# A change to a kernel

A Trainium2 kernel in raw Bass. Each change is traced through the code before it is run; then its result is given, and at the end why.

## The inputs

From the reference program:

~~~python
kernel_name = 'mk_xattn_seq_d4_seqx_r4_7d72c7'
~~~

The reference program's inputs, by name, type and shape:

~~~text
x: float32 [8, 256, 512]
ctx_2048: float32 [8, 256, 512]
mask_BxS2_bf1: bool [8, 256]
mask_1x1xSxS2_fc1: float32 [1, 1, 256, 256]
mask_Bx1xSxS2_ff1: float32 [8, 1, 256, 256]
L0_xattn_Wq: float32 [256, 256]
L0_xattn_Wk: float32 [256, 256]
L0_xattn_Wv: float32 [256, 256]
L0_xattn_Wo: float32 [256, 256]
L0_xattn_bo: float32 [256]
L1_xattn_ln1_w: float32 [512]
L1_xattn_ln1_b: float32 [512]
L1_xattn_q_w: float32 [512, 512]
L1_xattn_q_b: float32 [512]
L1_xattn_k_w: float32 [512, 512]
L1_xattn_k_b: float32 [512]
L1_xattn_v_w: float32 [512, 512]
L1_xattn_v_b: float32 [512]
L1_xattn_cproj_w: float32 [512, 512]
L1_xattn_cproj_b: float32 [512]
L1_xattn_ln2_w: float32 [512]
L1_xattn_ln2_b: float32 [512]
L1_xattn_fc_w: float32 [512, 2048]
L1_xattn_fc_b: float32 [2048]
L1_xattn_proj_w: float32 [2048, 512]
L1_xattn_proj_b: float32 [512]
L2_xattn_Wqkv0: float32 [3072, 256]
L2_xattn_Wqkv1: float32 [3072, 256]
L2_xattn_Winj0: float32 [3072, 256]
L2_xattn_Winj1: float32 [3072, 256]
L2_xattn_Wo: float32 [256, 1024]
L2_xattn_bo: float32 [256]
L2_xattn_r_w_bias: float32 [16, 64]
L3_xattn_ln1_s: float32 [512]
L3_xattn_ln1_b: float32 [512]
L3_xattn_w_qkv: float32 [512, 1536]
L3_xattn_b_qkv: float32 [1536]
L3_xattn_w_ao: float32 [512, 512]
L3_xattn_b_ao: float32 [512]
L3_xattn_ln2_s: float32 [512]
L3_xattn_ln2_b: float32 [512]
L3_xattn_w_q: float32 [512, 512]
L3_xattn_b_q: float32 [512]
L3_xattn_w_kv: float32 [512, 1024]
L3_xattn_b_kv: float32 [1024]
L3_xattn_w_co: float32 [512, 512]
L3_xattn_b_co: float32 [512]
L3_xattn_ln3_s: float32 [512]
L3_xattn_ln3_b: float32 [512]
L3_xattn_w1: float32 [512, 2048]
L3_xattn_b1: float32 [2048]
L3_xattn_w2: float32 [2048, 512]
L3_xattn_b2: float32 [512]
~~~

## The kernel

This version passes the check below. Parts that the changes do not touch are left out, as marked.

~~~python
from contextlib import ExitStack
import concourse.bass as bass
from concourse import mybir
from concourse.alu_op_type import AluOpType as ALU
F32 = mybir.dt.float32
F32R = mybir.dt.float32r
ACT = mybir.ActivationFunctionType
AX = mybir.AxisListType
P = 128
NB = 8
ROWS = 256
COLS = 512
BANK = 512
EPS = 1e-5
KEY_MASKED = -3.0e38
# ... lines 16 to 21 stand in the diff
def wait(eng, count, b, k, back=0):
# ... lines 23 to 28 stand in the diff
        run(b, False, False)
    run(NB, False, True)
def raw(ap):
    return ap.bitcast(F32)
# ... lines 33 to 36 left out
def attention_stage(nc, name, x_in, x_out, kv_in, weights, cols, ident_dram, *, head_dim, queries,
                    keys, halves=1, norm=False, self_kv=False, kv_also_q=False, key_mask=None,
                    fixed_mask=None, score_mask=None, channel_out=False, v_row=None, out_row=None,
                    norm_out=False, res_in=None):
    cols_dram, at_col, n_cols = cols
    NG = weights["o"].shape[0] // P
    CH = NG * P
    OW = weights["o"].shape[1]
    G = P // head_dim
    H = NG * G
    NI = queries // P
    NJ = keys // P
    II = BANK // keys
    SPG = NI // II
    QW = II * P
    UPG = SPG * G
    U = UPG * NG
    S = SPG * NG
# ... lines 55 to 57 left out
    VN = min(CH, BANK)
    NV = NJ * (CH // VN)
    KX = 4 if norm else 2
    KC = 0 if self_kv else kv_in.shape[1] // P
    scale = float(head_dim) ** -0.5
    from_x = [("x", k) for k in range(KX)]
    from_c = [("c", k) for k in range(KC)]
# ... lines 65 to 119 stand in the diff
            return ctx.enter_context(nc.sbuf_tensor(f"{name}_{what}", shape, dt))
        def pair(what, shape):
            return sb(what + "_high", shape, F32R), sb(what + "_low", shape, F32R)
        sems = []
        def sem(what):
            sems.append(nc.alloc_semaphore(f"{name}_{what}"))
            return sems[-1]
        def count(what, per):
            return Count(sem(what), per)
# ... lines 129 to 134 left out
        res = sb("res", [P, 2, COLS])
        if norm:
# ... lines 137 to 139 left out
            stats = sb("stats", [P, 2, 6])
            mean_var = sb("mean_var", [P, 2, 2])
            std = sb("std", [P, 2])
            rstd = sb("rstd", [P, 2])
        else:
            x2 = pair("x", [P, 2, COLS])
        if not self_kv:
            c_raw = sb("c_raw", [P, KC, keys])
            c2 = pair("c", [P, KC, keys])
        q_flat = sb("q_flat", [P, queries])
        q_part = sb("q_part", [P, queries], F32R)
# ... lines 151 to 159 stand in the diff
        inv_cols = sb("inv_cols", [P, QW])
        mixed32 = sb("mixed32", [P, 2, QW])
        mixed2 = pair("mixed", [P, NG, queries])
        y_sb = sb("y", [P, 2, COLS])
# ... lines 164 to 169 left out
        if key_mask is not None:
            mask_next = sb("mask_next", [P, keys], key_mask.dtype)
            mask_add = sb("mask_add", [P, 1, keys])
        elif masked:
            mask_mul = sb("mask_mul", [P, II, keys])
            mask_add = sb("mask_add", [P, II, keys])
# ... lines 176 to 189 stand in the diff
        ps_score = [ps(f"score{i}", [P, BANK]) for i in range(2)]
        ps_turn = [ps(f"turn{i}", [P, BANK]) for i in range(2)]
        ps_mix = [ps(f"mix{i}", [P, 2, BANK // 2]) for i in range(2)]
        w_loaded = [sem(f"weights_loaded{i}") for i in range(STAGING)]
        consts_in, x_loaded, c_loaded = sem("consts_in"), sem("x_loaded"), sem("c_loaded")
        res_loaded, mask_loaded = sem("res_loaded"), sem("mask_loaded")
        stored, setup = sem("stored"), sem("setup")
        passed_dve, passed_pool, passed_sp = sem("passed_dve"), sem("passed_pool"), sem("passed_sp")
        w_high, w_low = sem("weights_high"), sem("weights_low")
        in_ready = count("projected", len(in_items))
        scored, turned_ready, mix_ready = count("scored", U), count("turned", U), count("mixed", S + 2)
        stat_ready = count("stat_ready", 2)
        in_act, in_dve = count("in_taken_act", NG), count("in_taken_dve", len(in_dve_items))
        kept_act, kept_dve = count("turned_kept_act", U // 2), count("turned_kept_dve", U // 2)
        mix_taken, stat_taken = count("mix_taken", S + 2), count("stat_taken", 2)
        exped, maxed, inv_ready = count("exped", U), count("maxed", U), count("inverted", S)
        k_high, q_padded = count("k_high", NG), count("q_padded", NG)
# ... lines 207 to 212 left out
        sq_ready, std_n_ready, normed_out = count("squares", 1), count("std_n", 1), count("normed_out", 1)
        dve_chain = count("dve_chain", (2 if norm else 0) + 2 * S + (1 if norm_out else 0)
                          + (0 if not masked else U if key_mask is not None else 2 * U))
        pool_chain = count("pool_chain", 2 * NG + (1 if key_mask is not None else 0))
        n_setup = 2 + (1 if norm_out else 0) + (1 if HPT > 1 else 0) + (1 if fixed_mask is not None else 0)
        n_consts = 3 + (v_row is not None) + (out_row is not None) + (fixed_mask is not None)
        y_done, y_signals = (normed_out, 1) if norm_out else (mix_taken, S + 2)
        x_src = x_in.rearrange("b (k p) l -> b p k l", p=P)
        r_src = (x_in if res_in is None else res_in).rearrange("b (k p) l -> b p k l", p=P)
        y_dst = x_out.rearrange("b (k p) l -> b p k l", p=P)
# ... lines 223 to 229 stand in the diff
        for g in range(NG):
            pieces.append(("o", g, weights["o"][g * P:(g + 1) * P, :]))
        def pieces_through(which):
            return max(n for n, (kind, _, _) in enumerate(pieces) if kind == which) + 1
        def steps(first, last):
            for x, (kind, i, back) in enumerate(plan):
                if not (first and back) and not (last and not back):
                    yield x, kind, i, back
        with nc.Block() as block:
            @block.sync
            def _(sp):
                sp.dma_start(x_raw[:, :, :], x_src[0]).then_inc(x_loaded, 16)
                if not self_kv:
                    sp.dma_start(c_raw[:, :, :], c_src[0]).then_inc(c_loaded, 16)
                sp.dma_start(head_mask[:, :], weights["head_mask"]).then_inc(consts_in, 16)
                sp.dma_start(col[:, :], cols_dram).then_inc(consts_in, 16)
                sp.dma_start(ident[:, :], ident_dram).then_inc(consts_in, 16)
                if v_row is not None:
                    sp.dma_start(v_bias[:, :], v_row.partition_broadcast(P)).then_inc(consts_in, 16)
                if out_row is not None:
# ... lines 250 to 267 stand in the diff
                    else:
                        wait(sp, x_low, b, 0)
                    sp.dma_start(x_raw[:, :, :], x_src[b]).then_inc(x_loaded, 16)
                    if not self_kv:
                        wait(sp, c_low, b, 0)
                        sp.dma_start(c_raw[:, :, :], c_src[b]).then_inc(c_loaded, 16)
                    if key_mask is not None or score_mask is not None:
                        wait(sp, mask_ready, b, 0)
                        sp.sem_inc(passed_sp, 1)
                        mask_load(b)
                    wait(sp, y_done, b, y_signals, back=1)
                    sp.dma_start(y_dst[b - 1], y_sb[:, :, :]).then_inc(stored, 16)
                    sp.dma_start(res[:, :, :], r_src[b]).then_inc(res_loaded, 16)
                wait(sp, y_done, NB, y_signals, back=1)
                sp.dma_start(y_dst[NB - 1], y_sb[:, :, :]).then_inc(stored, 16)
                sp.wait_ge(stored, 16 * NB + 16)
            @block.gpsimd
            def _(pool):
                nc.gpsimd.memset(eps_col[:, :], EPS).then_inc(setup, 1)
# ... lines 287 to 291 left out
                nc.gpsimd.tensor_scalar(q_bias[:, :], col[:, at_col["q"]:at_col["q"] + NG], scale, 1.0,
                                        ALU.mult, ALU.mult).then_inc(setup, 1)
# ... lines 294 to 310 stand in the diff
                            for h in range(G):
                                nc.gpsimd.tensor_scalar(q2[0][:, i % 2, h, :], flat, head_mask[:, h:h + 1], 1.0,
                                                        ALU.mult, ALU.mult)
                            linked(nc.gpsimd.tensor_tensor(q_part[:, :], flat, raw(q_part[:, :]), ALU.subtract))
                            for h in range(G):
                                ins = nc.gpsimd.tensor_scalar(q2[1][:, i % 2, h, :], raw(q_part[:, :]),
                                                              head_mask[:, h:h + 1], 1.0, ALU.mult, ALU.mult)
                            ins.then_inc(q_padded.sem, 1)
                        elif kind == "mask" and (key_mask is not None or score_mask is not None):
                            pool.wait_ge(mask_loaded, 16 * b + 16)
                            wait(pool, maxed, b, 0)
                            pool.sem_inc(passed_pool, 1)
                            if key_mask is not None:
                                linked(nc.gpsimd.tensor_copy(mask_add[:, 0, :], mask_next[:, :]))
                                nc.gpsimd.tensor_scalar(mask_add[:, 0, :], mask_add[:, 0, :], -KEY_MASKED,
                                                        KEY_MASKED, ALU.mult, ALU.add).then_inc(mask_ready.sem, 1)
                            else:
                                nc.gpsimd.tensor_scalar(mask_mul[:, :, :], mask_next[:, :, :], 1.0, 1.0,
                                                        ALU.mult, ALU.mult)
                                nc.gpsimd.tensor_scalar(mask_add[:, :, :], mask_next[:, :, :], 10000.0, -10000.0,
                                                        ALU.mult, ALU.add).then_inc(mask_ready.sem, 1)
                        elif kind == "res" and out_row is not None:
                            pool.wait_ge(res_loaded, 16 * b + 16)
                            pool.sem_inc(passed_pool, 1)
# ... lines 335 to 358 stand in the diff
                        elif kind == "xsplit":
                            wait(act, in_dve, b, in_dve_items.index(("turnx", i)) + 1)
                            wait(act, in_ready, b, 0)
# ... lines 362 to 386 stand in the diff
                            wait(act, turned_ready, b, i + 1, back)
                            wait(act, mix_ready, b, i // G - 1, back)
                            nc.scalar.activation(turned[:, (i // G) % 2, i % G, :], ps_turn[i % 2][:, :], ACT.Copy
                                                 ).then_inc(kept_act.sem, 1)
                        elif kind == "keep":
                            g, st = divmod(i, SPG)
                            wait(act, mix_taken, b, i + 1, back)
                            nc.scalar.activation(mixed2[0][:, g, st * QW:(st + 1) * QW], mixed32[:, i % 2, :],
                                                 ACT.Copy).then_inc(mixed_high.sem, 1)
                        elif kind == "stat" and i == 0:
# ... lines 397 to 426 stand in the diff
                            wait(dve, high, b, 1)
                            nc.vector.tensor_tensor(dst[1][:, :, :], src[:, :, :], raw(dst[0][:, :, :]), ALU.subtract
                                                    ).then_inc(low.sem, 1)
                        elif kind == "stats":
# ... lines 431 to 443 stand in the diff
                            ins.then_inc(xn_ready.sem, 1)
                        elif kind == "turnx":
                            wait(dve, in_ready, b, in_items.index((kind, i)) + 1)
# ... lines 447 to 452 left out
                        elif kind == "xsplit":
                            wait(dve, x_high, b, i + 1)
                            nc.vector.tensor_tensor(x2[1][:, 2 * i:2 * i + 2, :], xt32[:, 2 * i:2 * i + 2, :],
# ... lines 456 to 462 stand in the diff
                                                           ALU.subtract).then_inc(in_dve.sem, 1)
                        elif kind == "v":
                            j, o = i % NJ, i // NJ
                            wait(dve, in_ready, b, in_items.index((kind, i)) + 1)
                            wait(dve, mix_ready, b, -2)
                            src = ps_in[bank_of[x]][:, 0:VN]
                            if HPT > 1:
                                wide = TW // HPT
                                dst = v_sb[:, j, :].rearrange("p (t e w) -> p t e w", e=HPT, w=TW)
                                sv = src.rearrange("p (t e w) -> p t e w", e=HPT, w=wide)
# ... lines 473 to 477 left out
                            else:
                                ins = nc.vector.tensor_copy(v_sb[:, j, o * VN:(o + 1) * VN], src)
                            ins.then_inc(in_dve.sem, 1)
                        elif kind == "score":
# ... lines 482 to 505 stand in the diff
                                wait(dve, turned_ready, b, i + 1, back)
                                wait(dve, mix_ready, b, i // G - 1, back)
                                nc.vector.tensor_copy(turned[:, (i // G) % 2, i % G, :], ps_turn[i % 2][:, :]
                                                      ).then_inc(kept_dve.sem, 1)
                            if i % G == G - 1:
# ... lines 511 to 524 stand in the diff
                        elif kind == "keep":
                            g, st = divmod(i, SPG)
                            at = slice(st * QW, (st + 1) * QW)
                            wait(dve, mixed_high, b, i + 1, back)
                            nc.vector.tensor_tensor(mixed2[1][:, g, at], mixed32[:, i % 2, :],
                                                    raw(mixed2[0][:, g, at]), ALU.subtract).then_inc(mixed_low.sem, 1)
                        elif kind == "out":
                            wait(dve, mix_ready, b, S + i + 1, back)
                            ps_out = ps_mix[i % 2][:, :, :].rearrange("p a n -> p (a n)")
                            if i == 0:
                                if out_row is not None:
                                    wait(dve, res_ready, b, 1, back)
                                else:
                                    dve.wait_ge(res_loaded, b * 16)
                                dve.wait_ge(stored, b * 16)
# ... lines 540 to 547 left out
                        elif kind == "stat" and i == 0:
                            wait(dve, stat_ready, b, 1, back)
                            for t in range(2):
                                ins = nc.vector.tensor_tensor(res[:, t, :], res[:, t, :], ps_in[bank_of[x]][:, :],
                                                              ALU.subtract)
# ... lines 553 to 565 stand in the diff
                iterations(dve, run)
            @block.tensor
            def _(pe):
                pe.wait_ge(consts_in, 16 * n_consts)
                pe.wait_ge(setup, n_setup)
                def bank_free(x, b, first, last):
# ... lines 572 to 579 left out
                    elif kind == "q":
                        wait(pe, in_act, b, i + 1, back)
# ... lines 582 to 586 left out
                def run(b, first, last):
                    seen = set()
                    def have(kinds):
                        for kind, _ in kinds:
                            if kind not in seen:
                                seen.add(kind)
                                wait(pe, x_low if kind == "x" else c_low, b, NXS if kind == "x" else 1)
                    def weights_split(which):
                        if first and which not in seen:
                            seen.add(which)
                            pe.wait_ge(w_low, pieces_through(which))
                    for x, kind, i, back in steps(first, last):
# ... lines 599 to 601 left out
                        if kind == "turnx":
# ... lines 603 to 605 left out
                                    a = (k % 2) * ROWS + t * P
                                    ins = nc.tensor.transpose(bank[:, a:a + P], xn[:, t, k * P:(k + 1) * P], ident[:, :])
# ... lines 608 to 615 stand in the diff
                                for m, s in enumerate(srcs):
                                    wb = h * len(srcs) + m
# ... lines 618 to 621 left out
                            ins.then_inc(in_ready.sem, 1)
                        elif kind == "v":
# ... lines 624 to 632 left out
                            ins.then_inc(in_ready.sem, 1)
                        elif kind == "score":
                            g, r = divmod(i, UPG)
                            st, h = divmod(r, G)
# ... lines 637 to 643 stand in the diff
                                              [part[:, g % 2, h, a:a + P] for part in q2],
                                              [part[:, g % 2, :] for part in k2], True, True)
                            ins.then_inc(scored.sem, 1)
                        elif kind == "turn":
                            wait(pe, exped, b, i + 1, back)
                            wait(pe, kept_act if i % 2 == 0 else kept_dve, b, i // 2, back)
                            for t in range(II):
# ... lines 651 to 657 stand in the diff
                            g, st = divmod(i, SPG)
                            wait(pe, inv_ready, b, i + 1, back)
                            wait(pe, mix_taken, b, i - 1, back)
                            wait(pe, kept_act, b, (i + 1) * G // 2, back)
                            wait(pe, kept_dve, b, (i + 1) * G // 2, back)
                            if i == 0:
                                wait(pe, in_dve, b, in_dve_items.index(("v", NV - 1)) + 1, back)
# ... lines 665 to 691 left out
                        elif kind == "stat" and i < 2:
# ... lines 693 to 696 left out
                            src = res if i == 0 else sq
# ... lines 698 to 708 left out
def mlp_stage(nc, name, x_in, x_out, w_up, w_down, out_row, cols, ident_dram):
# ... lines 710 to 713 left out
    plan, banks = [], []
# ... lines 715 to 723 left out
    NP = len(banks)
    act_items = [p for p in range(NP) if banks[p] == "act"]
    dve_items = [p for p in range(NP) if banks[p] == "dve"]
    with ExitStack() as ctx:
        def sb(what, shape, dt=F32):
            return ctx.enter_context(nc.sbuf_tensor(f"{name}_{what}", shape, dt))
        sems = []
        def sem(what):
            sems.append(nc.alloc_semaphore(f"{name}_{what}"))
# ... lines 733 to 739 left out
        res = sb("res", [P, 2, COLS])
# ... lines 741 to 743 left out
        y_sb = sb("y", [P, 2, COLS])
        stats = sb("stats", [P, 2, 6])
        mean_var = sb("mean_var", [P, 2, 2])
        std = sb("std", [P, 2])
        rstd = sb("rstd", [P, 2])
# ... lines 749 to 753 left out
        res_loaded = sem("res_loaded")
        stored = sem("stored")
# ... lines 756 to 758 left out
        chain = sem("dve_chain")
# ... lines 760 to 768 left out
        with nc.Block() as block:
# ... lines 770 to 858 left out
            def _(pe):
# ... lines 860 to 862 left out
                with pe.Fori(0, NB) as b:
                    for kind, i, p in plan:
                        q = p - NBANK
                        items, c = (act_items, took_act) if banks[q % NP] == "act" else (dve_items, took_dve)
# ... lines 867 to 938 left out
def layout(i):
# ... lines 940 to 944 left out
    def turned(m):
# ... lines 946 to 988 left out
~~~

## The check

Each version is built for the chip and then run in the instruction-level simulator with its race detector on. The run must end, and the outputs must be finite and agree with the reference within bounds. A version can fail by a data race, a semaphore race, a deadlock, NaN or inf, wrong values, a read of memory that it has not written, or a refusal by the build. The simulator fills memory that was never written with NaN and refuses most reads of bytes that still belong to an earlier tile.

## Change 1, to the kernel above

~~~diff
--- before.py
+++ after.py
@@ -16,6 +16,8 @@
 LOWEST = -3.4e38
 TURN_LAG = 2
 MIX_LAG = 4
+SLOTS = 4
+STAT_AT = (7, 9, 11, 13)
 class Count:
     def __init__(self, sem, per):
         self.sem, self.per = sem, per
@@ -23,6 +25,10 @@
     value = b * count.per + (k - back * count.per)
     if not (isinstance(value, int) and value <= 0):
         eng.wait_ge(count.sem, value)
+def chain_value(b, count, done, chained):
+    if "first" not in chained:
+        return done
+    return b * count.per + (done + chained["first"] - count.per)
 def iterations(eng, run):
     run(0, True, False)
     with eng.Fori(1, NB) as b:
@@ -65,55 +71,61 @@
     q_from = from_x + (from_c if kv_also_q else [])
     kv_from = q_from if (self_kv or kv_also_q) else from_c
     masked = key_mask is not None or fixed_mask is not None or score_mask is not None
+    BACK = UPG if UPG > 2 * MIX_LAG - 1 else 2 * UPG
+    first_back = U - BACK
+    aside = {}
+    def put(p, *items):
+        aside.setdefault(p, []).extend(items)
+    if norm:
+        put(-BACK, ("stats", 0))
+        put(-BACK + 1, ("root", 0))
+        if not self_kv:
+            put(-BACK + 2, ("split", "c"))
+        put(-BACK + 2, ("norm", 0))
+        put(-BACK + 3, ("turnx", 0), ("turnx", 1))
+        put(-BACK + 4, ("xsplit", 0), ("xsplit", 1))
+        put(-BACK + 5, ("q", 0))
+    else:
+        q_at = -max(2 * G, 5)
+        put(q_at - 3, ("split", "x"))
+        put(q_at - 2, ("split", "c"))
+        put(q_at, ("q", 0))
+    put(-2, ("k", 0))
+    for i in range(NV):
+        put(MIX_LAG - 1 + i * G // NV, ("v", i))
+    put(first_back - 1, ("res", 0))
     plan = []
-    fill = {}
-    if self_kv or kv_also_q:
-        fill = {0: [("stats", 0)] if norm else [("split", "x"), ("split", "c")],
-                1: [("norm", 0), ("turnx", 0), ("turnx", 1), ("xsplit", 0), ("xsplit", 1)] if norm else [],
-                3: [("q", 0)]}
-    else:
-        fill = {0: [("split", "c")] + ([("stats", 0)] if norm else [("split", "x")]),
-                1: [("norm", 0)] if norm else [],
-                2: [("turnx", 0), ("turnx", 1), ("xsplit", 0), ("xsplit", 1)] if norm else [],
-                3: [("q", 0)]}
-    first = U - UPG
-    for j in range(UPG + MIX_LAG + 2):
-        if j < UPG:
-            plan.append(("score", first + j, 1))
-        plan += [(kind, i, 0) for kind, i in fill.get(j, [])]
-        if j - TURN_LAG < UPG:
-            plan.append(("turn", first + j - TURN_LAG, 1))
-        if j == UPG:
+    for p in range(-BACK, first_back):
+        def at_unit(kind, x, per=1):
+            total = U // per
+            return (kind, x % total, 1 if x < 0 else 0)
+        n = p % U
+        g, r = divmod(n, UPG)
+        if r == 0 and g + 1 < NG:
+            plan.append(("q", g + 1, int(p < 0)))
+        if p == 0:
             plan.append(("mask", 0, 0))
-            plan.append(("k", 0, 0))
-        m = first + j - MIX_LAG
-        if m < U and m % G == G - 1:
-            plan.append(("mix", m // G, 1))
-        if m <= U and m % G == 0:
-            plan.append(("keep", m // G - 1, 1))
-    plan += [("v", i, 0) for i in range(NV)]
-    plan += [("out", 0, 1), ("out", 1, 1), ("res", 0, 0)]
-    for n in range(first):
-        g, r = divmod(n, UPG)
-        if r == 0:
-            plan.append(("q", g + 1, 0))
-        plan.append(("score", n, 0))
-        if r == 0:
-            plan.append(("k", g + 1, 0))
-        if n >= TURN_LAG:
-            plan.append(("turn", n - TURN_LAG, 0))
-        if norm_out and n in (1, 4, 7):
-            plan.append(("stat", (1, 4, 7).index(n), 1))
-        m = n - MIX_LAG
-        if m >= 0 and m % G == G - 1:
-            plan.append(("mix", m // G, 0))
-        if m > 0 and m % G == 0:
-            plan.append(("keep", m // G - 1, 0))
+        plan.append(at_unit("score", p))
+        if r == 0 and g + 1 < NG:
+            plan.append(("k", g + 1, int(p < 0)))
+        before = [item for item in aside.get(p, []) if item[0] != "v"]
+        plan += [(kind, i, 0) for kind, i in before]
+        plan.append(at_unit("turn", p - TURN_LAG))
+        m = p - MIX_LAG
+        if m % G == 0:
+            plan.append(at_unit("keep", m // G - 1, G))
+        if p in (MIX_LAG, MIX_LAG + max(1, G // 2)):
+            plan.append(("out", int(p > MIX_LAG), 1))
+        if m % G == G - 1:
+            plan.append(at_unit("mix", m // G, G))
+        plan += [(kind, i, 0) for kind, i in aside.get(p, []) if kind == "v"]
+        if norm_out and p in STAT_AT:
+            plan.append(("stat", STAT_AT.index(p), 1))
     bank_users = [x for x, (kind, i, _) in enumerate(plan)
                   if kind in ("q", "k", "v", "turnx") or (kind == "stat" and i < 2)]
     assert len(bank_users) % 2 == 0
     bank_of = {x: n % 2 for n, x in enumerate(bank_users)}
-    in_items = [plan[x][:2] for x in bank_users if plan[x][0] != "stat"]
+    in_items = [plan[x][:2] for back in (0, 1) for x in bank_users if plan[x][0] != "stat" and plan[x][2] == back]
     in_dve_items = [it for it in in_items if it[0] != "q"]
     with ExitStack() as ctx:
         def sb(what, shape, dt=F32):
@@ -151,9 +163,9 @@
         q2 = pair("q", [P, 2, G, queries])
         k2 = pair("k", [P, 2, keys])
         v_sb = sb("v", [P, NJ, H * TW if HPT > 1 else CH])
-        probs = sb("probs", [P, 3, BANK])
+        probs = sb("probs", [P, SLOTS, BANK])
         turned = sb("turned", [P, 2, G, BANK])
-        neg_max = sb("neg_max", [P, 4, II])
+        neg_max = sb("neg_max", [P, SLOTS, II])
         row_sum = sb("row_sum", [P, 2, II, G])
         inv_sum = sb("inv_sum", [P, 2, II, G])
         inv_wide = sb("inv_wide", [P, 2, II, P])
@@ -176,14 +188,15 @@
             if score_mask is not None:
                 mask_next = sb("mask_next", [P, II, keys])
         if masked:
-            s_masked = sb("s_masked", [P, 3, BANK])
-            row_max = sb("row_max", [P, 4, II])
+            s_masked = sb("s_masked", [P, SLOTS, BANK])
+            row_max = sb("row_max", [P, SLOTS, II])
         if norm_out:
             ones = sb("ones", [P, P])
             sq = y_sb
-            std_n = sb("std_n", [P, COLS])
-        STAGING = 4
-        stage_of = turned[:, :, :, :].rearrange("p a g n -> p (a g) n")
+            rstd_n = y_sb[:, 1, :]
+        staging = ([turned[:, a, g, :] for a in range(2) for g in range(2)] + [probs[:, a, :] for a in range(2)]
+                   + [y_sb[:, a, :] for a in range(2)])
+        STAGING = len(staging)
         def ps(what, shape):
             return ctx.enter_context(nc.psum_tensor(f"{name}_{what}", shape, F32))
         ps_in = [ps(f"in{i}", [P, BANK]) for i in range(2)]
@@ -223,7 +236,7 @@
         if not self_kv:
             c_src = kv_in.rearrange("b (k p) l -> b p k l", p=P)
         pieces = []
-        for which, n_from in (("k", len(kv_from)), ("q", len(q_from)), ("v", len(kv_from))):
+        for which, n_from in (("q", len(q_from)), ("k", len(kv_from)), ("v", len(kv_from))):
             for h in range(halves):
                 for i in range(n_from):
                     pieces.append((which, h * n_from + i, weights[which][h][i]))
@@ -250,18 +263,19 @@
                     sp.dma_start(o_bias[:, :], out_row.partition_broadcast(P)).then_inc(consts_in, 16)
                 if fixed_mask is not None:
                     sp.dma_start(mask_mul[:, :, :], fixed_mask).then_inc(consts_in, 16)
-                for n, (which, block_i, src) in enumerate(pieces):
-                    if n >= STAGING:
-                        sp.wait_ge(w_low, n - STAGING + 1)
-                    sp.dma_start(stage_of[:, n % STAGING, 0:src.shape[1]], src).then_inc(w_loaded[n % STAGING], 16)
-                sp.sem_inc(stored, 16)
                 def mask_load(b):
                     if key_mask is not None:
                         sp.dma_start(mask_next[:, :], key_mask[b].partition_broadcast(P)).then_inc(mask_loaded, 16)
                     elif score_mask is not None:
                         sp.dma_start(mask_next[:, :, :], score_mask(b)).then_inc(mask_loaded, 16)
-                mask_load(0)
-                sp.dma_start(res[:, :, :], r_src[0]).then_inc(res_loaded, 16)
+                for n, (which, block_i, src) in enumerate(pieces):
+                    if n == pieces_through("k"):
+                        mask_load(0)
+                        sp.dma_start(res[:, :, :], r_src[0]).then_inc(res_loaded, 16)
+                    if n >= STAGING:
+                        sp.wait_ge(w_low, n - STAGING + 1)
+                    sp.dma_start(staging[n % STAGING][:, 0:src.shape[1]], src).then_inc(w_loaded[n % STAGING], 16)
+                sp.sem_inc(stored, 16)
                 with sp.Fori(1, NB) as b:
                     if norm:
                         wait(sp, xn_ready, b, 0)
@@ -294,17 +308,18 @@
                 if fixed_mask is not None:
                     nc.gpsimd.tensor_scalar(mask_add[:, :, :], mask_mul[:, :, :], 10000.0, -10000.0,
                                             ALU.mult, ALU.add).then_inc(setup, 1)
+                chained = {}
                 def run(b, first, last):
-                    link = [0]
+                    done = [0]
                     def linked(ins):
-                        link[0] += 1
+                        done[0] += 1
                         ins.then_inc(pool_chain.sem, 1)
-                        wait(pool, pool_chain, b, link[0])
+                        pool.wait_ge(pool_chain.sem, chain_value(b, pool_chain, done[0], chained))
                         pool.sem_inc(passed_pool, 1)
                     for _, kind, i, back in steps(first, last):
                         if kind == "q":
-                            wait(pool, in_act, b, i + 1)
-                            wait(pool, scored, b, (i - 1) * UPG)
+                            wait(pool, in_act, b, i + 1, back)
+                            wait(pool, scored, b, (i - 1) * UPG, back)
                             pool.sem_inc(passed_pool, 1)
                             flat = q_flat[:, :]
                             linked(nc.gpsimd.tensor_scalar(q_part[:, :], flat, 1.0, 1.0, ALU.mult, ALU.mult))
@@ -335,24 +350,32 @@
                             for t in range(2):
                                 ins = nc.gpsimd.tensor_tensor(res[:, t, :], res[:, t, :], o_bias[:, :], ALU.add)
                             ins.then_inc(res_ready.sem, 1)
+                    if first:
+                        chained["first"] = done[0]
                 iterations(pool, run)
             @block.scalar
             def _(act):
-                for n, (which, i, src) in enumerate(pieces):
-                    act.wait_ge(w_loaded[n % STAGING], 16 * (n // STAGING + 1))
-                    nc.scalar.activation(w[which][0][:, i, :], stage_of[:, n % STAGING, 0:src.shape[1]], ACT.Copy
-                                         ).then_inc(w_high, 1)
+                split_until = [0]
+                def split_weights(which):
+                    for n in range(split_until[0], pieces_through(which)):
+                        kind, i, src = pieces[n]
+                        act.wait_ge(w_loaded[n % STAGING], 16 * (n // STAGING + 1))
+                        nc.scalar.activation(w[kind][0][:, i, :], staging[n % STAGING][:, 0:src.shape[1]], ACT.Copy
+                                             ).then_inc(w_high, 1)
+                        split_until[0] = n + 1
                 act.wait_ge(consts_in, 16 * n_consts)
                 act.wait_ge(setup, n_setup)
                 def run(b, first, last):
                     for x, kind, i, back in steps(first, last):
+                        if first and kind in ("q", "k", "score"):
+                            split_weights("o" if kind == "score" else kind)
                         if kind == "split":
                             src, dst, loaded, high = ((x_raw, x2, x_loaded, x_high) if i == "x"
                                                       else (c_raw, c2, c_loaded, c_high))
                             act.wait_ge(loaded, 16 * b + 16)
                             wait(act, in_ready, b, 0)
                             nc.scalar.activation(dst[0][:, :, :], src[:, :, :], ACT.Copy).then_inc(high.sem, 1)
-                        elif kind == "norm":
+                        elif kind == "root":
                             wait(act, mv_ready, b, 1)
                             nc.scalar.activation(std[:, :], mean_var[:, :, 1], ACT.Sqrt, bias=eps_col[:, 0:1]
                                                  ).then_inc(std_ready.sem, 1)
@@ -362,25 +385,25 @@
                             nc.scalar.activation(x2[0][:, 2 * i:2 * i + 2, :], xt32[:, 2 * i:2 * i + 2, :], ACT.Copy
                                                  ).then_inc(x_high.sem, 1)
                         elif kind == "q":
-                            wait(act, in_ready, b, in_items.index((kind, i)) + 1)
-                            wait(act, q_padded, b, i)
+                            wait(act, in_ready, b, in_items.index((kind, i)) + 1, back)
+                            wait(act, q_padded, b, i, back)
                             nc.scalar.activation(q_flat[:, :], ps_in[bank_of[x]][:, 0:queries], ACT.Identity,
                                                  bias=q_bias[:, i:i + 1], scale=scale).then_inc(in_act.sem, 1)
                         elif kind == "k":
-                            wait(act, in_ready, b, in_items.index((kind, i)) + 1)
-                            wait(act, scored, b, (i - 1) * UPG)
+                            wait(act, in_ready, b, in_items.index((kind, i)) + 1, back)
+                            wait(act, scored, b, (i - 1) * UPG, back)
                             c = at_col["k"] + i
                             nc.scalar.activation(k2[0][:, i % 2, :], ps_in[bank_of[x]][:, 0:keys], ACT.Identity,
                                                  bias=col[:, c:c + 1]).then_inc(k_high.sem, 1)
                         elif kind == "score":
                             wait(act, maxed, b, i + 1, back)
-                            wait(act, turned_ready, b, i - 2, back)
+                            wait(act, turned_ready, b, i + 1 - SLOTS, back)
                             wait(act, inv_ready, b, i // G - 1, back)
-                            src = s_masked[:, i % 3, :] if masked else ps_score[i % 2][:, :]
+                            src = s_masked[:, i % SLOTS, :] if masked else ps_score[i % 2][:, :]
                             for t in range(II):
                                 ins = nc.scalar.activation(
-                                    probs[:, i % 3, t * keys:(t + 1) * keys], src[:, t * keys:(t + 1) * keys],
-                                    ACT.Exp, bias=neg_max[:, i % 4, t:t + 1],
+                                    probs[:, i % SLOTS, t * keys:(t + 1) * keys], src[:, t * keys:(t + 1) * keys],
+                                    ACT.Exp, bias=neg_max[:, i % SLOTS, t:t + 1],
                                     accum_out=row_sum[:, (i // G) % 2, t, i % G:i % G + 1])
                             ins.then_inc(exped.sem, 1)
                         elif kind == "turn" and i % 2 == 0:
@@ -397,30 +420,34 @@
                             act.wait_ge(stored, b * 16)
                             wait(act, stat_taken, b, 1, back)
                             nc.scalar.activation(sq[:, :, :], res[:, :, :], ACT.Square).then_inc(sq_ready.sem, 1)
-                        elif kind == "stat" and i == 1:
+                        elif kind == "stat" and i == 2:
                             wait(act, stat_taken, b, 2, back)
-                            nc.scalar.activation(std_n[:, :], std_n[:, :], ACT.Sqrt).then_inc(std_n_ready.sem, 1)
+                            nc.scalar.activation(rstd_n, rstd_n, ACT.Sqrt).then_inc(std_n_ready.sem, 1)
                 iterations(act, run)
             @block.vector
             def _(dve):
-                for n, (which, i, src) in enumerate(pieces):
-                    dve.wait_ge(w_high, n + 1)
-                    nc.vector.tensor_tensor(w[which][1][:, i, :], stage_of[:, n % STAGING, 0:src.shape[1]],
-                                            raw(w[which][0][:, i, :]), ALU.subtract).then_inc(w_low, 1)
+                split_until = [0]
+                def split_weights(which):
+                    for n in range(split_until[0], pieces_through(which)):
+                        kind, i, src = pieces[n]
+                        dve.wait_ge(w_high, n + 1)
+                        nc.vector.tensor_tensor(w[kind][1][:, i, :], staging[n % STAGING][:, 0:src.shape[1]],
+                                                raw(w[kind][0][:, i, :]), ALU.subtract).then_inc(w_low, 1)
+                        split_until[0] = n + 1
                 dve.wait_ge(consts_in, 16 * n_consts)
                 dve.wait_ge(setup, n_setup)
                 chained = {}
                 def run(b, first, last):
                     done = [0]
-                    def linked(ins, back, apart=False):
+                    def linked(ins, apart=False):
                         done[0] += 1
                         ins.then_inc(dve_chain.sem, 1)
-                        left = chained.get("first", 0)
-                        value = done[0] if first else b * dve_chain.per + (done[0] + left - dve_chain.per)
-                        dve.wait_ge(dve_chain.sem, value)
+                        dve.wait_ge(dve_chain.sem, chain_value(b, dve_chain, done[0], chained))
                         if apart:
                             dve.sem_inc(passed_dve, 1)
                     for x, kind, i, back in steps(first, last):
+                        if first and kind in ("q", "k", "score"):
+                            split_weights("o" if kind == "score" else kind)
                         if kind == "split":
                             src, dst, high, low = ((x_raw, x2, x_high, x_low) if i == "x"
                                                    else (c_raw, c2, c_high, c_low))
@@ -431,13 +458,13 @@
                             dve.wait_ge(x_loaded, 16 * b + 16)
                             for t in range(2):
                                 ins = nc.vector.bn_stats(stats[:, t, :], x_raw[:, t, :])
-                            linked(ins, back, apart=True)
+                            linked(ins, apart=True)
                             for t in range(2):
                                 ins = nc.vector.bn_aggr(mean_var[:, t, :], stats[:, t, :])
                             ins.then_inc(mv_ready.sem, 1)
                         elif kind == "norm":
                             wait(dve, std_ready, b, 1)
-                            linked(nc.vector.reciprocal(rstd[:, :], std[:, :]), back)
+                            linked(nc.vector.reciprocal(rstd[:, :], std[:, :]))
                             for t in range(2):
                                 ins = nc.vector.tensor_scalar(xn[:, t, :], x_raw[:, t, :], mean_var[:, t, 0:1],
                                                               rstd[:, t:t + 1], ALU.subtract, ALU.mult)
@@ -456,7 +483,7 @@
                                                     raw(x2[0][:, 2 * i:2 * i + 2, :]), ALU.subtract
                                                     ).then_inc(x_low.sem, 1)
                         elif kind == "k":
-                            wait(dve, k_high, b, i + 1)
+                            wait(dve, k_high, b, i + 1, back)
                             c = at_col["k"] + i
                             nc.vector.scalar_tensor_tensor(k2[1][:, i % 2, :], ps_in[bank_of[x]][:, 0:keys],
                                                            col[:, c:c + 1], raw(k2[0][:, i % 2, :]), ALU.add,
@@ -482,24 +509,24 @@
                             if i == 0 and (key_mask is not None or score_mask is not None):
                                 wait(dve, mask_ready, b, 1)
                             wait(dve, scored, b, i + 1, back)
-                            wait(dve, exped, b, i - 2, back)
+                            wait(dve, exped, b, i + 1 - SLOTS, back)
                             if key_mask is not None:
                                 dve.sem_inc(passed_dve, 1)
                             s = ps_score[i % 2][:, :].rearrange("p (t k) -> p t k", t=II)
                             if not masked:
-                                nc.vector.tensor_reduce(neg_max[:, i % 4, :], s, AX.X, ALU.max, negate=True
+                                nc.vector.tensor_reduce(neg_max[:, i % SLOTS, :], s, AX.X, ALU.max, negate=True
                                                         ).then_inc(maxed.sem, 1)
                             else:
-                                sm = s_masked[:, i % 3, :].rearrange("p (t k) -> p t k", t=II)
+                                sm = s_masked[:, i % SLOTS, :].rearrange("p (t k) -> p t k", t=II)
                                 if key_mask is None:
-                                    linked(nc.vector.tensor_tensor(sm, s, mask_mul[:, :, :], ALU.mult), back, apart=True)
+                                    linked(nc.vector.tensor_tensor(sm, s, mask_mul[:, :, :], ALU.mult), apart=True)
                                 for t in range(II):
                                     ins = nc.vector.tensor_tensor_reduce(
                                         sm[:, t, :], s[:, t, :] if key_mask is not None else sm[:, t, :],
                                         mask_add[:, 0 if key_mask is not None else t, :],
-                                        1.0, LOWEST, ALU.add, ALU.max, row_max[:, i % 4, t:t + 1])
-                                linked(ins, back)
-                                nc.vector.tensor_scalar(neg_max[:, i % 4, :], row_max[:, i % 4, :], -1.0, None,
+                                        1.0, LOWEST, ALU.add, ALU.max, row_max[:, i % SLOTS, t:t + 1])
+                                linked(ins)
+                                nc.vector.tensor_scalar(neg_max[:, i % SLOTS, :], row_max[:, i % SLOTS, :], -1.0, None,
                                                         ALU.mult).then_inc(maxed.sem, 1)
                         elif kind == "turn":
                             if i % 2 == 1:
@@ -511,14 +538,14 @@
                                 s = i // G
                                 wait(dve, exped, b, i + 1, back)
                                 wait(dve, mix_ready, b, s - 1, back)
-                                linked(nc.vector.reciprocal(inv_sum[:, s % 2, :, :], row_sum[:, s % 2, :, :]), back)
+                                linked(nc.vector.reciprocal(inv_sum[:, s % 2, :, :], row_sum[:, s % 2, :, :]))
                                 src = inv_sum[:, s % 2, :, :].unsqueeze(3).to_broadcast([P, II, G, head_dim])
                                 dst = inv_wide[:, s % 2, :, :].rearrange("p t (g d) -> p t g d", g=G)
                                 nc.vector.tensor_copy(dst, src).then_inc(inv_ready.sem, 1)
                         elif kind == "mix":
                             wait(dve, mix_ready, b, i + 1, back)
                             wait(dve, mix_taken, b, i, back)
-                            linked(nc.vector.tensor_copy(inv_cols[:, :], ps_mix[i % 2][:, 1, 0:QW]), back)
+                            linked(nc.vector.tensor_copy(inv_cols[:, :], ps_mix[i % 2][:, 1, 0:QW]))
                             wait(dve, mixed_low, b, i - 1, back)
                             nc.vector.tensor_tensor(mixed32[:, i % 2, :], ps_mix[i % 2][:, 0, 0:QW],
                                                     inv_cols[:, :], ALU.mult).then_inc(mix_taken.sem, 1)
@@ -553,13 +580,13 @@
                             ins.then_inc(stat_taken.sem, 1)
                         elif kind == "stat" and i == 1:
                             wait(dve, stat_ready, b, 2, back)
-                            nc.vector.tensor_scalar(std_n[:, :], ps_in[bank_of[x]][:, :], 1.0, EPS, ALU.mult, ALU.add
+                            nc.vector.tensor_scalar(rstd_n, ps_in[bank_of[x]][:, :], 1.0, EPS, ALU.mult, ALU.add
                                                     ).then_inc(stat_taken.sem, 1)
-                        elif kind == "stat" and i == 2:
+                        elif kind == "stat" and i == 3:
                             wait(dve, std_n_ready, b, 1, back)
-                            linked(nc.vector.reciprocal(std_n[:, :], std_n[:, :]), back)
+                            linked(nc.vector.reciprocal(rstd_n, rstd_n))
                             for t in range(2):
-                                ins = nc.vector.tensor_tensor(y_sb[:, t, :], res[:, t, :], std_n[:, :], ALU.mult)
+                                ins = nc.vector.tensor_tensor(y_sb[:, t, :], res[:, t, :], rstd_n, ALU.mult)
                             ins.then_inc(normed_out.sem, 1)
                     if first:
                         chained["first"] = done[0]
@@ -608,8 +635,9 @@
                             ins.then_inc(in_ready.sem, 1)
                         elif kind in ("q", "k"):
                             srcs = q_from if kind == "q" else kv_from
-                            have(srcs)
-                            weights_split(kind)
+                            if not back:
+                                have(srcs)
+                                weights_split(kind)
                             hl = (queries if kind == "q" else keys) // halves
                             for h in range(halves):
                                 at = slice(h * hl, (h + 1) * hl)
@@ -637,7 +665,7 @@
                             if r == 0:
                                 wait(pe, q_padded, b, g + 1, back)
                                 wait(pe, in_dve, b, in_dve_items.index(("k", g)) + 1, back)
-                            wait(pe, exped, b, i - 1, back)
+                            wait(pe, maxed if masked else exped, b, i - 1, back)
                             for t in range(II):
                                 a = (st * II + t) * P
                                 ins = product(nc, ps_score[i % 2][:, t * keys:(t + 1) * keys],
@@ -651,7 +679,7 @@
                                 for jc in range(NJ):
                                     a = (jc * II + t) * P
                                     c = t * keys + jc * P
-                                    ins = nc.tensor.transpose(ps_turn[i % 2][:, a:a + P], probs[:, i % 3, c:c + P],
+                                    ins = nc.tensor.transpose(ps_turn[i % 2][:, a:a + P], probs[:, i % SLOTS, c:c + P],
                                                               ident[:, :])
                             ins.then_inc(turned_ready.sem, 1)
                         elif kind == "mix":
~~~

### Trace

1. The hunks, in order.
 - Constants `SLOTS = 4` and `STAT_AT` are new.
 - `chain_value` replaces the inline count for chain semaphores.
 - The plan is rebuilt. It runs `p` from `-BACK` to `first_back - 1`, with lags 2 and 4, and items of the previous batch carry back=1. `in_items` now lists back=0 items first.
 - `probs`, `neg_max`, `s_masked` and `row_max` go to 4 slots. `std_n` becomes `rstd_n`, a part of `y_sb`.
 - Weight staging uses `turned`, `probs` and `y_sb`, 8 slots. Piece order becomes q, k, v, o, and the mask and res loads move among the pieces.
 - Pool uses `chain_value`, and its q waits take `back`.
 - Scalar and vector split weights lazily by kind. `root` separates from `norm`, and the stat indices move.
 - On the tensor engine, `have` and `weights_split` are skipped for back items, and masked scores wait on `maxed`.

2. Staging: can a staged weight be overwritten before it is split? The first score on each of the two engines calls `split_weights("o")`, which finishes every piece. The first exp into `probs` waits on `maxed`, which vector posts after its own subtractions, and VectorE's queue is strict FIFO. `turned` and `y_sb` are written later still. This closes for `probs`.

3. Staging progress: piece n of 8 or more waits `w_low >= n - 7`. Vector reaches q after stats/root/norm or the splits, whose inputs were loaded before any piece. Constants are also loaded before the pieces, so `act.wait_ge(consts_in, ...)` in front of the splits is met. The mask load sits after the k pieces, and vector's k split comes before its first mask wait. No cycle appears in batch 0.

4. Four slots: exp i waits `turned_ready` at i+1-4 = i-3, so unit i-4, the earlier holder of slot i%4, has been transposed. Vector's score i waits `exped` at i-3, which protects `neg_max` and `s_masked`. Across a batch this needs U divisible by 4; G=2, UPG=8, NG=4, for instance, gives U=32.

5. Score banks: score i waits on count i-1, so unit i-2, which used the same bank, has been read. With a mask, `maxed` follows vector's reads of that bank, and exp then reads `s_masked`. Closed.

6. Chain counts: in batch 0 `done` is the value. In iteration b the value is b*per + done + first - per, which at b=1 is first + done. That is the running total, so the chains agree.

7. Back items of q and k: with BACK = 2*UPG, q and k of group NG-1 run at p = -BACK, ahead of the new batch's bank users. `in_items` places them last in their own batch, and the counter reaches the same order. `bank_free` is mostly left out and is not judged.

8. Now the `mix_ready` counter, with S+2 counts per batch: S mixes, then two outs, as `wait(dve, mix_ready, b, S + i + 1, back)` shows. The increments themselves are in left-out lines, but that wait fixes the outs as counts S+1 and S+2. Does the new plan keep the increments in that order? The last mix of the previous batch comes where m = p-4 = -1, thus p=3. Out 0 is at p=4, out 1 at p = 4 + max(1, G//2). For G=2 out 1 and mix 0 both fall at p=5, with out appended first. For G=4 they fall at 6 and 7. The order holds.

9. Who waits on those counts? Scalar's turn of an even unit has `wait(act, mix_ready, b, i // G - 1, back)`. For unit 0 with back=0 and b=1, k = -1 and the value is 1*(S+2) - 1 = S+1. That asks for out 0 of batch 0, not just its mixes. In the old plan the outs of the previous batch came before any new turn, so the value was met. In the new plan unit 0 is turned at p=2 and out 0 comes at p=4.

10. Is that only a stall, or can the tensor engine still reach out 0? Iteration b=1 by hand:
 - p=2: scalar does exp 2, then stands at turn 0 waiting for S+1. `exped` counts units 0, 1 and 2 of this batch.
 - p=2, tensor engine: score 2 and the transposes of unit 0 proceed.
 - p=3: score 3 needs `exped` 2, met. Turn 1 needs `kept_dve` at 0 for this batch, met. Mix S-1 brings `mix_ready` to S.
 - p=4: score 4 needs count 3, met by exp 2 (or by `maxed` with a mask). The next plan item is turn 2, because `plan.append(at_unit("turn", p - TURN_LAG))` stands above the out append.

11. Turn 2 on the tensor engine has `wait(pe, kept_act if i % 2 == 0 else kept_dve, b, i // 2, back)`: `kept_act` must reach U//2 + 1. The only increment of that value is the scalar copy of unit 0, the very instruction held behind `mix_ready >= S+1`. Out 0 follows turn 2 in the tensor engine's own program, so its wait blocks it. The cycle is closed: scalar turn 0 waits for out 0, out 0 is behind turn 2, turn 2 waits for scalar turn 0.

12. Does another line release it? In batch 0 the value is -1 and `wait` skips it, so batch 0 passes. Vector's inversion for set 0 waits `mix_ready` at s-1 = -1, the same S+1, and cannot help. Vector's `v` wait was written as -2, which the last mix meets, but the turn waits stay at -1. The cycle does not depend on G, as p=4 holds turn 2 and out 0 for any G.

13. The remaining places: `rstd_n` lies in `y_sb[:, 1, :]` beside `sq`. Vector writes it after `stat_ready` 2, which follows the matmuls that read `sq`. The last multiply for t=0 writes the other half, and t=1 writes in place. No earlier fault shows.

14. The cycle in steps 9 to 11 is met in the first loop iteration on every schedule, since it rests on semaphore counts and program order alone. The possible slot or bank questions are weaker. The forecast is a hang at batch 1.

Verdict before the run: it deadlocks (chance of passing: 6 in 100).

### Result

The version deadlocked.

~~~text
DeadlockException: Deadlock detected!
simulate(): machine quiescent with 15 timeline(s) still parked — deadlock:
  Core 0: ACT waits for PE, PE waits for ACT.
  The program has branches, so an instruction said to be still to come may never run.
  Core 0: ACT is stuck at I-757 (Activation, kernel.py:412): l0_mixed (Sem123) is 8 and must be >= 9. PE I-2851 (Matmult, kernel.py:701) adds 1 on each pass of its loop, and PE is stuck in that loop at I-3485; 16 more instructions would add to it.
  Core 0: PE is stuck at I-3485 (Matmult, kernel.py:682): l0_turned_kept_act (Sem127) is 32 and must be >= 33. ACT I-438 (Activation, kernel.py:412) adds 1 on each pass of its loop, and ACT is stuck in that loop at I-757; 48 more instructions would add to it.
  Core 0: DVE is stuck at I-1753 (TensorCopy, kernel.py:5
~~~

## Trying a fix

Steps 9 to 11 found it. With S = 8, ACT's unit 0 asks `mixed` for S+1 = 9 and PE's turn 2 asks `turned_kept_act` for 33. The buffer's last reader is mix S-2, so sets 0 and 1 need k = s - 3. DVE's copy and inversion share the slip.

~~~diff
--- before.py
+++ after.py
@@ -409,5 +409,5 @@
                         elif kind == "turn" and i % 2 == 0:
                             wait(act, turned_ready, b, i + 1, back)
-                            wait(act, mix_ready, b, i // G - 1, back)
+                            wait(act, mix_ready, b, i // G - (1 if i >= 2 * G else 3), back)
                             nc.scalar.activation(turned[:, (i // G) % 2, i % G, :], ps_turn[i % 2][:, :], ACT.Copy
                                                  ).then_inc(kept_act.sem, 1)
@@ -532,5 +532,5 @@
                             if i % 2 == 1:
                                 wait(dve, turned_ready, b, i + 1, back)
-                                wait(dve, mix_ready, b, i // G - 1, back)
+                                wait(dve, mix_ready, b, i // G - (1 if i >= 2 * G else 3), back)
                                 nc.vector.tensor_copy(turned[:, (i // G) % 2, i % G, :], ps_turn[i % 2][:, :]
                                                       ).then_inc(kept_dve.sem, 1)
@@ -538,5 +538,5 @@
                                 s = i // G
                                 wait(dve, exped, b, i + 1, back)
-                                wait(dve, mix_ready, b, s - 1, back)
+                                wait(dve, mix_ready, b, s - (1 if s > 1 else 3), back)
                                 linked(nc.vector.reciprocal(inv_sum[:, s % 2, :, :], row_sum[:, s % 2, :, :]))
                                 src = inv_sum[:, s % 2, :, :].unsqueeze(3).to_broadcast([P, II, G, head_dim])
~~~

Set 0 now asks for S-1 and set 1 for S, the counts of the mixes that last read `turned` and `inv_wide`; both precede the new writes in the plan. Later sets keep their counts, and the outs read neither buffer. The remaining risk is a hidden fault: with G = 8, out 1 stands at p = 8 behind stat 0 at p = 7, which would likely hang a stage that has both `norm_out` and G = 8. Chance of passing: 77 in 100.

The patched version stopped with an error in the simulator.

~~~text
ValueError: sem-ge-reg wait on semaphore #123 (l1_mixed) compares with register Activation_tmp_4980 = -2, which the hardware reads as unsigned 4294967294. A wait value must be between 0 and 2147483647.
~~~

### A second try, on top of the first

The first try's cause held: the message now names `l1_mixed`, so the cycle in l0 is gone. Its patch fell short, as its k = s - 3 also reaches items with back=1. In `wait` the value is b*per + k - per, which at b=1 is k alone: -2 for set 1. For instance G = 4, U = 16, BACK = 8 turns units 6 and up with back=1, and unit 6 is in set 1. The integer test skips a negative count only outside the loop; the register reads it as unsigned. A back item whose k is negative needs only counts of batch b-2, all made in earlier iterations, so k may be raised to 0: the value is then 0 at b=1 and stronger later. Doing this in `wait` covers both turn copies, the inversion and every other count with `back`.

~~~diff
--- before.py
+++ after.py
@@ -23,4 +23,6 @@
         self.sem, self.per = sem, per
 def wait(eng, count, b, k, back=0):
+    if back:
+        k = max(k, 0)
     value = b * count.per + (k - back * count.per)
     if not (isinstance(value, int) and value <= 0):
~~~

No back item can now ask for less than 0, and for b of 2 or more it asks for a full batch b-2, whose outs ran in the iteration before, so no new cycle arises. Items with back=0 keep the first patch's counts, at least per - 3 in the loop. The risk left is a later stage: a plan order such as stat 0 ahead of out 1 with G = 8, or a fault in left-out lines. Chance of passing: 77 in 100.

The patched version passed the check.

The pass confirms that both patches together end the hang and the negative wait in the simulator; no chip was run. They cure the fault: the waits of the batch's first turns no longer ask for out 0. The matmuls that read `turned` and `inv_wide` stand in left-out lines (665 to 691), so that only the mixes read them is taken from the printed waits. "The buffer's last reader is mix S-2" is false for set 1, whose last reader is mix S-1; k = -2 asks for it rightly. The first patch itself made the -2: `i // G - 1` gave unit 6 a 0. The first message gives l0 U = 64 and S = 8, thus G = 8, but no printed line shows whether a stage has both `norm_out` and G = 8.

## Why change 1 failed

The rule: where no other order protects the buffer, the wait must cover its last reader, and it may ask for more only if none of the increments it asks for is queued behind an instruction that needs the waiter. Here k = -1 asks for S+1, which is out 0, and out 0 is queued behind turn 2. Before the change the old plan queued both outs ahead of the batch's first turn, so the surplus was harmless.

The copies' waits also repeat an order: `turned_ready` comes from a transpose queued after that mix, and the Trainium skill's TensorE page has matmuls complete in program order. Vector's own mix step has already waited for the mix before `inv_wide` is rewritten.

Second rule: a count below zero is skipped as a Python integer, but inside the loop it sits in a register and is read as unsigned.

A chip would hang too: the semaphore values and program order come from the code.

The trace in hindsight. The forecast was right, and steps 9 to 11 decided it; they hold. Step 1 is wrong in that `neg_max` and `row_max` go to 4 slots: both had 4 before, and only `probs` and `s_masked` grow from 3. Step 13's "beside `sq`" is wrong in wording: `sq = y_sb` makes `rstd_n` the second half of `sq`, and the order that the step gives is what covers the overlap. Steps 7, 8 and 13 leaned partly on left-out lines (`bank_free`, the `mix_ready` increments, the stat matmuls). The first message settles that the PE matmult feeds `l0_mixed`. It left the slot and bank checks of steps 4, 5 and 13 open; the pass of the patched version covers them in the simulator only. The error in `l1_mixed` came from the first patch and not from the change, so the trace had no occasion to find it.

To carry over. When a plan is reordered across batches, recompute each cross-batch wait on a counter that also counts other items, here `mix_ready` with its two outs, and check that the awaited increment is not behind an instruction that needs the waiter. Then check that the new count is not negative in the first loop iteration, for items of the previous batch too.
